# A change to a kernel

A Trainium2 kernel in raw Bass. Each change is traced through the code before it is run; then its result is given, and at the end why.

## The inputs

From the reference program:

~~~python
kernel_name = 'mk_dlrm_tower_d1_rec_r8_7f6306'
~~~

The reference program's inputs, by name, type and shape:

~~~text
r_dense_features: float32 [512, 128]
ids: int32 [512, 26]
tbl_0: float32 [125000, 128]
tbl_1: float32 [1000, 128]
tbl_2: float32 [12500, 128]
tbl_3: float32 [12500, 128]
tbl_4: float32 [12500, 128]
tbl_5: float32 [1250, 128]
tbl_6: float32 [1000, 128]
tbl_7: float32 [12500, 128]
tbl_8: float32 [12500, 128]
tbl_9: float32 [1250, 128]
tbl_10: float32 [12500, 128]
tbl_11: float32 [12500, 128]
tbl_12: float32 [1250, 128]
tbl_13: float32 [12500, 128]
tbl_14: float32 [1000, 128]
tbl_15: float32 [1250, 128]
tbl_16: float32 [1250, 128]
tbl_17: float32 [1250, 128]
tbl_18: float32 [1000, 128]
tbl_19: float32 [1000, 128]
tbl_20: float32 [1000, 128]
tbl_21: float32 [1000, 128]
tbl_22: float32 [1000, 128]
tbl_23: float32 [1250, 128]
tbl_24: float32 [1250, 128]
tbl_25: float32 [1250, 128]
W_top1: float32 [607, 512]
b_top1: float32 [512]
W_top2: float32 [512, 256]
b_top2: float32 [256]
W_top3: float32 [256, 1]
~~~

## The kernel

This version passes the check below.

~~~python
from contextlib import ExitStack
import concourse.bass as bass
from concourse import mybir
F32 = mybir.dt.float32
I32 = mybir.dt.int32
U32 = mybir.dt.uint32
F32R = mybir.dt.float32r
ALU = mybir.AluOpType
ACT = mybir.ActivationFunctionType
P = 128
B = 512
D = 128
F = 26
N = F + 1
TILES = B // P
H1, H2 = 512, 256
QUAD = 32
QUADS = P // QUAD
BLOCKS = P // QUADS
CHUNKS = 4
FIRST_R, LAST_R = 16, 20
REPEAT = LAST_R - FIRST_R + 1
ROWS = N + REPEAT
UNDER = [(0, 0, 4, 21, ROWS), (1, 0, 4, 16, ROWS), (2, 0, 2, 25, ROWS), (2, 2, 4, 10, ROWS), (3, 0, 4, 12, ROWS)]
OVER = [(0, 0, 4, 0, 21), (1, 0, 4, 4, 21), (2, 0, 2, 8, 21), (2, 2, 4, 21, 10), (3, 0, 4, 23, 10)]
TABLE_ROWS = [125000, 1000, 12500, 12500, 12500, 1250, 1000, 12500, 12500, 1250, 12500, 12500, 1250,
              12500, 1000, 1250, 1250, 1250, 1000, 1000, 1000, 1000, 1000, 1250, 1250, 1250]
LOOKED_UP = 11
TP = 125
SPREAD = 112
by_size = sorted(range(F), key=lambda f: TABLE_ROWS[f])
LOOKUPS = by_size[:LOOKED_UP]
GATHERED = by_size[LOOKED_UP:]
SLOT_TABLE = [None] + GATHERED + LOOKUPS
TURNED = 1 + len(GATHERED)
NBLK = [TABLE_ROWS[f] // TP for f in LOOKUPS]
MAX_BLOCKS = max(NBLK)
SIZES = sorted(set(NBLK))
RAW = 3
PARTS = 2
HOT = 16
BY_SCALAR = 2
PER_COMPARE = 4
SUMS = 4
FIRST_HOT = [sum(NBLK[:j]) for j in range(LOOKED_UP)]
BY_VECTOR = [n - BY_SCALAR for n in NBLK]
assert all(TABLE_ROWS[f] % TP == 0 for f in LOOKUPS)
PER_GROUP = 4
GROUPS = [list(range(a, a + PER_GROUP)) for a in range(0, TURNED, PER_GROUP)]
assert TURNED == FIRST_R
NG = len(GROUPS)
TURNS = [(t, g) for t in range(TILES) for g in range(NG)]
QUARTERS = H1 // P
PER_BANK = QUARTERS // 2
HALVES = 2
HALF = BLOCKS // HALVES
PAIRS = P // 2
KEEP = 2
AHEAD = 1
LAST_GATE = LOOKED_UP
IDS_PARTS = [(1, 2), (2, 4), (4, LOOKED_UP)]
WEIGHTS_AFTER = 6
LAYER1 = QUARTERS * (1 + CHUNKS)
LOOK_TURNS = [(step, n) for n in range(LOOKED_UP) for step in ("look", "turn")]
TENSOR_STEPS = LOOK_TURNS + [
    ("products", 0), ("turn", 11), ("products", 1), ("turn", 12), ("layer1", 0), ("turn", 13), ("products", 2),
    ("turn", 14), ("layer1", 1), ("turn", 15), ("products", 3), ("layer2", 0), ("layer1", 2), ("layer2", 1),
    ("layer3", 0), ("layer2", 2), ("layer3", 1), ("layer1", 3), ("layer3", 2), ("layer2", 3), ("layer3", 3),
]
VECTOR_STEPS = [
    ("weights", 0), ("products", 0), ("turn", 11), ("products", 1), ("turn", 12), ("turn", 13), ("products", 2),
    ("turn", 14), ("turn", 15), ("products", 3), ("layer3", 0), ("layer3", 1), ("layer3", 2), ("layer3", 3),
]
SCALAR_STEPS = [
    ("products", 0), ("products", 1), ("layer1", 0), ("products", 2), ("layer1", 1), ("layer2", 0),
    ("products", 3), ("layer1", 2), ("layer2", 1), ("layer2", 2), ("layer1", 3), ("layer2", 3),
]
def product_rows():
    held = {}
    for k, c0, c1, m, rows in UNDER + OVER:
        for c in range(c0, c1):
            for n in range(rows):
                held[c, QUAD * k + n] = (n if n < N else n - N + FIRST_R, m + c - c0)
    where, seen = {}, set()
    for at, (n, m) in sorted(held.items()):
        if n != m and (min(n, m), max(n, m)) not in seen:
            seen.add((min(n, m), max(n, m)))
            where[at] = (n, m)
    assert len(seen) == N * (N - 1) // 2
    return where
def dlrm_tower(nc, dense, idx_rows, ids_look, tables, w1, w2, small, out):
    with ExitStack() as ctx:
        def sb(name, shape, dt=F32):
            return ctx.enter_context(nc.sbuf_tensor(name, shape, dt))
        def psum(name, shape):
            return ctx.enter_context(nc.psum_tensor(name, shape, F32))
        def sem(name):
            return ctx.enter_context(nc.semaphore(name))
        idx = sb("idx", [P, TILES, F], I32)
        dense_rows = sb("dense_rows", [P, TILES, D])
        vecs = sb("vecs", [P, KEEP, TURNED - 1, D])
        vecs_t = sb("vecs_t", [P, TILES, PAIRS, ROWS, 2])
        dense_t = sb("dense_t", [P, TILES, P])
        ident = sb("ident", [P, P])
        w1_sb = sb("w1_sb", [P, 2 + CHUNKS, H1])
        w2_sb = sb("w2_sb", [P, H1 // P, H2])
        small_sb = sb("small_sb", [P, 8])
        b1_col, b2_col, w3_col = small_sb[:, 0:4], small_sb[:, 4:6], small_sb[:, 6:8]
        prods = sb("prods", [P, 2, CHUNKS, P])
        h1 = sb("h1", [P, 2, H1 // P, P])
        h2 = sb("h2", [P, 2, H2 // P, P])
        ids_all = sb("ids_all", [P, LOOKED_UP, B], I32)
        ids_row = sb("ids_row", [1, B], I32)
        ids_row_f = sb("ids_row_f", [1, B], F32R)
        ones = sb("ones", [1, P], F32R)
        row_of = sb("row_of", [P, len(SIZES), MAX_BLOCKS])
        table = sb("table", [P, RAW, MAX_BLOCKS, D])
        table_hi = sb("table_hi", [P, PARTS, MAX_BLOCKS, D], F32R)
        table_lo = sb("table_lo", [P, PARTS, MAX_BLOCKS, D], F32R)
        one_hot = sb("one_hot", [P, HOT, B], F32R)
        distance = sb("distance", [P, BY_SCALAR, B])
        one = sb("one", [P, 1])
        warm = sb("warm", [P, 1])
        y_sb = distance[0:1, 0, :]
        turned = [psum(f"turned{i}", [P, PER_GROUP, P]) for i in range(2)]
        gram = [psum(f"gram{i}", [P, HALVES, 512]) for i in range(2)]
        gram_cols = [g[:, :, 0:N * HALF].rearrange("p h (m b) -> p h m b", b=HALF) for g in gram]
        looked_up = [g[:, h, :] for h in range(HALVES) for g in gram]
        h1_ps = [psum(f"h1_ps{i}", [P, H1 // P, P]) for i in range(2)]
        h2_ps = [turned[o][:, 0, :] for o in range(2)]
        y_ps = gram[0][0:1, 0, 0:P]
        ids_for_dve = h1_ps[0][:].rearrange("p o r -> p (o r)")
        ids_for_act = looked_up[SUMS - 1]
        rows_ps = h1_ps[1][:, 2, 0:len(SIZES) * MAX_BLOCKS].rearrange("p (i c) -> p i c", c=MAX_BLOCKS)
        idx_in = sem("idx_in")
        dense_in = sem("dense_in")
        w_in = sem("w_in")
        row_in = sem("row_in")
        ones_ok = sem("ones_ok")
        row_f_ok = sem("row_f_ok")
        ids_ps_ok = sem("ids_ps_ok")
        ids_in = [sem(f"ids_in{i}") for i in range(len(IDS_PARTS))]
        table_in = [sem(f"table_in{i}") for i in range(RAW)]
        rows_ok = sem("rows_ok")
        hi_ok = sem("hi_ok")
        lo_ok = sem("lo_ok")
        rows_ps_ok = sem("rows_ps_ok")
        one_ok = sem("one_ok")
        hot_dve = sem("hot_dve")
        hot_act = sem("hot_act")
        distance_ok = sem("distance_ok")
        hot_used = sem("hot_used")
        look_out = sem("look_out")
        gathered = [[sem(f"gathered{t}_{g}") for g in range(NG)] for t in range(TILES)]
        ident_zero = sem("ident_zero")
        ident_ok = sem("ident_ok")
        w_dense_ok = sem("w_dense_ok")
        turned_ok = sem("turned_ok")
        slots_act = sem("slots_act")
        slots_dve = sem("slots_dve")
        gram_ok = sem("gram_ok")
        prods_dve = sem("prods_dve")
        prods_act = sem("prods_act")
        h1_ok = sem("h1_ok")
        h1_out = sem("h1_out")
        h2_ok = sem("h2_ok")
        h2_out = sem("h2_out")
        y_ok = sem("y_ok")
        y_out = sem("y_out")
        stored = sem("stored")
        BY_ENGINE = (QUADS // 2) * (len(UNDER) + len(OVER))
        def looked(j):
            return FIRST_HOT[j] + NBLK[j]
        def outs(first, n):
            return sum(2 if i % NG == 0 else 1 for i in range(first, n + 1))
        def turn_is_out(engine, n):
            if n < LOOKED_UP:
                engine.wait_ge(slots_act, outs(0, n))
            else:
                engine.wait_ge(slots_dve, outs(LOOKED_UP, n))
        def load_table(engine, j):
            f = LOOKUPS[j]
            rows = tables[f].rearrange("(p c) d -> p c d", p=TP)
            if j >= RAW:
                engine.wait_ge(lo_ok, j - RAW + 1)
            for a, b in [(0, SPREAD), (SPREAD, TP)]:
                engine.dma_start(table[a:b, j % RAW, 0:NBLK[j], :], rows[a:b]).then_inc(table_in[j % RAW], 16)
        def copy_slots(engine, copy, done, n):
            t, g = TURNS[n]
            engine.wait_ge(turned_ok, n + 1)
            slots = GROUPS[g]
            src = turned[n % 2][:].rearrange("d s (r x) -> d s r x", x=2)
            if g == 0:
                copy(dense_t[:, t, :], turned[n % 2][:, 0, :]).then_inc(done, 1)
            copy(vecs_t[:, t, :, slots[0]:slots[-1] + 1, :].rearrange("d r s x -> d s r x"),
                 src[:, 0:len(slots)]).then_inc(done, 1)
        def copy_products(engine, copy, done, t, quads):
            engine.wait_ge(gram_ok, t + 1)
            if t >= 2:
                engine.wait_ge(h1_ok, 2 * (t - 1))
            def move(q, k, c0, c1, m, rows):
                src = gram_cols[t % 2][QUAD * q:QUAD * q + rows, :, m:m + c1 - c0, :]
                dst = prods[QUAD * k:QUAD * k + rows, t % 2, c0:c1, QUAD * q:QUAD * (q + 1)]
                return copy(dst.rearrange("p c (h b) -> p c h b", h=HALVES), src.rearrange("p h c b -> p c h b"))
            for q in quads:
                for part in UNDER:
                    move(q, *part).then_inc(done, 1)
            for i, q in enumerate(quads):
                for n, part in enumerate(OVER):
                    engine.wait_ge(done, BY_ENGINE * t + len(UNDER) * i + n + 1)
                    move(q, *part).then_inc(done, 1)
        block = ctx.enter_context(nc.Block())
        @block.sync
        def _(sp):
            def load_ids(i):
                a, b = IDS_PARTS[i]
                sp.dma_start(ids_all[:, a:b, :].rearrange("p j b -> p (j b)"),
                             ids_look[0:1, a * B:b * B].to_broadcast([P, (b - a) * B])).then_inc(ids_in[i], 16)
            sp.dma_start(idx[:], idx_rows).then_inc(idx_in, 16)
            sp.dma_start(ids_row[:], ids_look[0:1, 0:B]).then_inc(row_in, 16)
            load_ids(0)
            load_table(sp, 1)
            sp.dma_start(dense_rows[:], dense).then_inc(dense_in, 16)
            load_ids(1)
            load_table(sp, 2)
            load_ids(2)
            for j in range(3, LOOKED_UP):
                load_table(sp, j)
                if j == WEIGHTS_AFTER:
                    sp.dma_start(w1_sb[:], w1).then_inc(w_in, 16)
                    sp.dma_start(w2_sb[:], w2).then_inc(w_in, 16)
                    sp.dma_start(small_sb[:], small).then_inc(w_in, 16)
            sp.wait_ge(y_out, TILES)
            sp.dma_start(out.rearrange("b o -> o b"), y_sb).then_inc(stored, 16)
            sp.wait_ge(stored, 16)
        @block.gpsimd
        def _(pool):
            def gather(t, g):
                n = NG * t + g
                if n > AHEAD:
                    pool.wait_ge(turned_ok, min(n - AHEAD, LAST_GATE))
                for s in GROUPS[g]:
                    if s:
                        f = SLOT_TABLE[s]
                        nc.gpsimd.indirect_dma_start(
                            out=vecs[:, t % KEEP, s - 1, :], out_offset=None, in_=tables[f],
                            in_offset=bass.IndirectOffsetOnAxis(
                                ap=idx[:, t, f:f + 1].bitcast(U32), axis=0),
                        ).then_inc(gathered[t][g], 16)
            for i, nb in enumerate(SIZES):
                nc.gpsimd.iota(row_of[:, i, 0:nb], pattern=[[1, nb]], base=0, channel_multiplier=nb,
                               allow_small_or_imprecise_dtypes=True).then_inc(rows_ok, 1)
            nc.gpsimd.memset(ident[:], 0.0).then_inc(ident_zero, 1)
            pool.wait_ge(ident_zero, 1)
            nc.gpsimd.affine_select(out=ident[:], in_=ident[:], compare_op=ALU.not_equal, fill=1.0, base=0,
                                    pattern=[[-1, P]], channel_multiplier=1).then_inc(ident_ok, 1)
            pool.wait_ge(idx_in, 16)
            for t, g in TURNS:
                gather(t, g)
        @block.tensor
        def _(pe):
            def layer1(t, n):
                o, c = divmod(n, 1 + CHUNKS)
                if n == 0:
                    pe.wait_ge(prods_dve, BY_ENGINE * (t + 1))
                    pe.wait_ge(prods_act, BY_ENGINE * (t + 1))
                    if t == 0:
                        pe.wait_ge(w_in, 48)
                        pe.wait_ge(w_dense_ok, 1)
                if n % (LAYER1 // 2) == 0 and t >= 1:
                    pe.wait_ge(h1_out, QUARTERS * (t - 1) + o + PER_BANK)
                cols = slice(o * P, (o + 1) * P)
                to = h1_ps[o // PER_BANK][:, o % PER_BANK, :]
                if c == 0:
                    nc.tensor.matmul(to, w1_sb[:, 0, cols], dense_t[:, t, :], start=True, stop=False)
                elif n % (LAYER1 // 2) < LAYER1 // 2 - 1:
                    nc.tensor.matmul(to, w1_sb[:, 1 + c, cols], prods[:, t % 2, c - 1, :], start=False,
                                     stop=(c == CHUNKS))
                else:
                    nc.tensor.matmul(to, w1_sb[:, 1 + c, cols], prods[:, t % 2, c - 1, :], start=False,
                                     stop=True).then_inc(h1_ok, 1)
            def mlp1(t):
                for n in range(LAYER1):
                    layer1(t, n)
            def mlp2(t):
                if t >= 1:
                    pe.wait_ge(h2_out, 2 * t)
                for half in range(2):
                    for o in range(H2 // P):
                        for c in range(PER_BANK * half, PER_BANK * (half + 1)):
                            if o == 0:
                                pe.wait_ge(h1_out, QUARTERS * t + c + 1)
                            mm = nc.tensor.matmul(h2_ps[o], w2_sb[:, c, o * P:(o + 1) * P], h1[:, t % 2, c, :],
                                                  start=(c == 0), stop=(c == H1 // P - 1))
                        if half == 1:
                            mm.then_inc(h2_ok, 1)
            def mlp3(t):
                if t == 0:
                    pe.wait_ge(prods_dve, BY_ENGINE * 3)
                    pe.wait_ge(prods_act, BY_ENGINE * 3)
                if t >= 1:
                    pe.wait_ge(y_out, t)
                for c in range(H2 // P):
                    pe.wait_ge(h2_out, 2 * t + c + 1)
                    mm = nc.tensor.matmul(y_ps, w3_col[:, c:c + 1], h2[:, t % 2, c, :],
                                          start=(c == 0), stop=(c == H2 // P - 1))
                mm.then_inc(y_ok, 1)
            def turn(n):
                t, g = TURNS[n]
                slots = GROUPS[g]
                if n == 0:
                    pe.wait_ge(ident_ok, 1)
                    pe.wait_ge(dense_in, 16)
                pe.wait_ge(gathered[t][g], 16 * sum(s > 0 for s in slots))
                if n >= 2:
                    turn_is_out(pe, n - 2)
                for i, s in enumerate(slots):
                    mm = nc.tensor.transpose(turned[n % 2][:, i, :],
                                             vecs[:, t % KEEP, s - 1, :] if s else dense_rows[:, t, :], ident[:])
                mm.then_inc(turned_ok, 1)
            def look_up(j):
                if j >= SUMS:
                    pe.wait_ge(look_out, j - SUMS + 1)
                pe.wait_ge(hi_ok, j + 1)
                for c in range(NBLK[j]):
                    k = FIRST_HOT[j] + c
                    if c < BY_VECTOR[j]:
                        pe.wait_ge(hot_dve, sum(BY_VECTOR[:j]) + c + 1)
                    else:
                        pe.wait_ge(hot_act, BY_SCALAR * j + c - BY_VECTOR[j] + 1)
                    nc.tensor.matmul(looked_up[j % SUMS], table_hi[0:TP, j % PARTS, c, :], one_hot[0:TP, k % HOT, :],
                                     start=(c == 0), stop=False)
                pe.wait_ge(lo_ok, j + 1)
                for c in range(NBLK[j]):
                    k = FIRST_HOT[j] + c
                    nc.tensor.matmul(looked_up[j % SUMS], table_lo[0:TP, j % PARTS, c, :], one_hot[0:TP, k % HOT, :],
                                     start=False, stop=(c == NBLK[j] - 1)).then_inc(hot_used, 1)
            def products(t):
                turn_is_out(pe, min(NG * (t + 1), LOOKED_UP) - 1)
                turn_is_out(pe, NG * (t + 1) - 1)
                if t == 0:
                    pe.wait_ge(look_out, LOOKED_UP)
                if t >= 2:
                    pe.wait_ge(prods_dve, BY_ENGINE * (t - 1))
                    pe.wait_ge(prods_act, BY_ENGINE * (t - 1))
                for blk in range(BLOCKS):
                    for q in range(QUADS):
                        r = QUAD * q + blk
                        x = vecs_t[:, t, r // 2, :, r % 2]
                        mm = nc.tensor.matmul(
                            gram_cols[t % 2][QUAD * q:QUAD * q + ROWS, blk // HALF, :, blk % HALF],
                            x[:, 0:ROWS], x[:, 0:N], start=True, stop=True)
                mm.then_inc(gram_ok, 1)
            pe.wait_ge(ones_ok, 1)
            pe.wait_ge(row_f_ok, 1)
            for ids in (ids_for_dve, ids_for_act):
                nc.tensor.matmul(ids, ones[:], ids_row_f[:], start=True, stop=True).then_inc(ids_ps_ok, 1)
            for step, i in TENSOR_STEPS:
                if step == "turn":
                    turn(i)
                elif step == "look":
                    look_up(i)
                elif step == "products":
                    products(i)
                elif step == "layer1":
                    mlp1(i)
                elif step == "layer2":
                    mlp2(i)
                else:
                    mlp3(i)
        @block.vector
        def _(dve):
            def copy_y(t):
                dve.wait_ge(y_ok, t + 1)
                nc.vector.tensor_copy(y_sb[:, t * P:(t + 1) * P], y_ps).then_inc(y_out, 1)
            def make_one_hot(j):
                for i, (a, b) in enumerate(IDS_PARTS):
                    if j == a:
                        dve.wait_ge(ids_in[i], 16)
                if j == 0:
                    dve.wait_ge(ids_ps_ok, 1)
                c = 0
                while c < BY_VECTOR[j]:
                    k = FIRST_HOT[j] + c
                    n = min(PER_COMPARE, BY_VECTOR[j] - c, HOT - k % HOT)
                    if k + n > HOT:
                        dve.wait_ge(hot_used, k + n - HOT)
                    ids = ids_for_dve[0:TP, :].unsqueeze(1) if j == 0 else ids_all[0:TP, j:j + 1, :]
                    rows = (row_of if j == 0 else rows_ps)[0:TP, SIZES.index(NBLK[j]), c:c + n].unsqueeze(2)
                    nc.vector.tensor_tensor(one_hot[0:TP, k % HOT:k % HOT + n, :], ids.to_broadcast([TP, n, B]),
                                            rows.to_broadcast([TP, n, B]), ALU.is_equal).then_inc(hot_dve, n)
                    c += n
            def split_table(j):
                dve.wait_ge(hi_ok, j + 1)
                if j >= PARTS:
                    dve.wait_ge(hot_used, looked(j - PARTS))
                nc.vector.tensor_tensor(table_lo[0:TP, j % PARTS, 0:NBLK[j], :], table[0:TP, j % RAW, 0:NBLK[j], :],
                                        table_hi[0:TP, j % PARTS, 0:NBLK[j], :].bitcast(F32),
                                        ALU.subtract).then_inc(lo_ok, 1)
            nc.vector.memset(one[:], 1.0).then_inc(one_ok, 1)
            dve.wait_ge(one_ok, 1)
            nc.vector.tensor_copy(ones[:], one[0:1, :].to_broadcast([1, P])).then_inc(ones_ok, 1)
            dve.wait_ge(rows_ok, len(SIZES))
            for i, nb in enumerate(SIZES):
                nc.vector.tensor_copy(rows_ps[0:TP, i, 0:nb], row_of[0:TP, i, 0:nb]).then_inc(rows_ps_ok, 1)
            dve.wait_ge(rows_ps_ok, len(SIZES))
            for j in range(LOOKED_UP):
                make_one_hot(j)
                split_table(j)
            for step, i in VECTOR_STEPS:
                if step == "turn":
                    copy_slots(dve, nc.vector.tensor_copy, slots_dve, i)
                elif step == "products":
                    copy_products(dve, nc.vector.tensor_copy, prods_dve, i, [0, 1])
                elif step == "weights":
                    dve.wait_ge(w_in, 48)
                    nc.vector.tensor_tensor(w1_sb[:, 0, :], w1_sb[:, 0, :], w1_sb[:, 1, :], ALU.add)\
                        .then_inc(w_dense_ok, 1)
                else:
                    copy_y(i)
        @block.scalar
        def _(act):
            def relu1(t):
                if t == 0:
                    act.wait_ge(w_in, 48)
                if t >= 2:
                    act.wait_ge(h2_ok, 2 * (t - 1))
                for o in range(H1 // P):
                    if o % PER_BANK == 0:
                        act.wait_ge(h1_ok, 2 * t + o // PER_BANK + 1)
                    nc.scalar.activation(h1[:, t % 2, o, :], h1_ps[o // PER_BANK][:, o % PER_BANK, :], ACT.Relu,
                                         bias=b1_col[:, o:o + 1]).then_inc(h1_out, 1)
            def relu2(t):
                if t >= 2:
                    act.wait_ge(y_ok, t - 1)
                for o in range(H2 // P):
                    act.wait_ge(h2_ok, 2 * t + o + 1)
                    nc.scalar.activation(h2[:, t % 2, o, :], h2_ps[o], ACT.Relu,
                                         bias=b2_col[:, o:o + 1]).then_inc(h2_out, 1)
            def table_hi_part(j):
                act.wait_ge(table_in[j % RAW], 32 * (j // RAW + 1))
                if j >= PARTS:
                    act.wait_ge(hot_used, looked(j - PARTS))
                nc.scalar.copy(table_hi[0:TP, j % PARTS, 0:NBLK[j], :], table[0:TP, j % RAW, 0:NBLK[j], :])\
                    .then_inc(hi_ok, 1)
            def slots_of_lookup(j):
                act.wait_ge(hot_used, looked(j))
                s = TURNED + j
                again = s + N - FIRST_R if s <= LAST_R else s
                slots = vecs_t[:, :, :, s:again + 1:N - FIRST_R, :].rearrange("p t r s x -> p s (t r) x")
                sums = looked_up[j % SUMS].rearrange("p (s r x) -> p s r x", s=1, x=2)
                nc.scalar.copy(slots, sums.to_broadcast(slots.shape)).then_inc(look_out, 1)
            def make_one_hot_blocks(j):
                if j == 0:
                    act.wait_ge(rows_ok, len(SIZES))
                    act.wait_ge(ids_ps_ok, 2)
                for i, (a, b) in enumerate(IDS_PARTS):
                    if j == a:
                        act.wait_ge(ids_in[i], 16)
                for i in range(BY_SCALAR):
                    c = BY_VECTOR[j] + i
                    if j:
                        act.wait_ge(hot_act, BY_SCALAR * (j - 1) + i + 1)
                    at = row_of[0:TP, SIZES.index(NBLK[j]), c:c + 1]
                    ids = ids_all[0:TP, j, :] if j else ids_for_act[0:TP, :]
                    nc.scalar.activation(distance[0:TP, i, :], ids, ACT.Square, bias=at,
                                         scale=-1.0).then_inc(distance_ok, 1)
                for i in range(BY_SCALAR):
                    k = FIRST_HOT[j] + BY_VECTOR[j] + i
                    act.wait_ge(distance_ok, BY_SCALAR * j + i + 1)
                    if k >= HOT:
                        act.wait_ge(hot_used, k - HOT + 1)
                    nc.scalar.activation(one_hot[0:TP, k % HOT, :], distance[0:TP, i, :], ACT.Relu, bias=one[0:TP],
                                         scale=-1.0).then_inc(hot_act, 1)
            act.wait_ge(one_ok, 1)
            nc.scalar.activation(warm[:], one[:], ACT.Relu)
            load_table(act, 0)
            act.wait_ge(row_in, 16)
            nc.scalar.copy(ids_row_f[:], ids_row[:]).then_inc(row_f_ok, 1)
            for j in range(PARTS):
                table_hi_part(j)
                make_one_hot_blocks(j)
            for j in range(LOOKED_UP):
                slots_of_lookup(j)
                if j + PARTS < LOOKED_UP:
                    table_hi_part(j + PARTS)
                    make_one_hot_blocks(j + PARTS)
                copy_slots(act, nc.scalar.copy, slots_act, j)
            for step, t in SCALAR_STEPS:
                if step == "products":
                    copy_products(act, nc.scalar.copy, prods_act, t, [2, 3])
                elif step == "layer1":
                    relu1(t)
                else:
                    relu2(t)
def kernel(**inputs):
    import numpy as np
    import concourse.bacc as bacc
    from concourse.bass_utils import run_bass_kernel_spmd
    nc = bacc.Bacc("TRN2", target_bir_lowering=False, num_devices=1)
    arrays = {}
    def given(name, a):
        a = np.ascontiguousarray(a)
        arrays[name] = a
        return nc.dram_tensor(name, a.shape, mybir.dt.from_np(a.dtype), kind="ExternalInput").ap()
    w = np.asarray(inputs["W_top1"])
    w1 = np.zeros((P, 2 + CHUNKS, H1), w.dtype)
    w1[:, 0] = w[0:D]
    w1[:, 1] = w[w.shape[0] - D:]
    number = {}
    for n in range(N):
        for m in range(n + 1, N):
            number[n, m] = len(number)
    feature = [0] + [1 + f for f in SLOT_TABLE[1:]]
    for (c, p), pair in product_rows().items():
        w1[p, 2 + c] = w[D + number[tuple(sorted(feature[s] for s in pair))]]
    w2 = np.asarray(inputs["W_top2"]).reshape(H1 // P, P, H2).transpose(1, 0, 2)
    cols = [np.asarray(inputs[k]).reshape(-1, P).T for k in ("b_top1", "b_top2", "W_top3")]
    ids = np.asarray(inputs["ids"])
    dense = given("dense", np.asarray(inputs["r_dense_features"]).reshape(TILES, P, D).transpose(1, 0, 2))
    idx_rows = given("idx_rows", ids.reshape(TILES, P, F).transpose(1, 0, 2))
    ids_look = given("ids_look", ids.T[LOOKUPS].reshape(1, LOOKED_UP * B))
    tables = [given(f"tbl_{f}", inputs[f"tbl_{f}"]) for f in range(F)]
    w1 = given("w1", w1)
    w2 = given("w2", w2)
    small = given("small", np.concatenate(cols, axis=1))
    out = nc.dram_tensor("y", (B, 1), F32, kind="ExternalOutput").ap()
    dlrm_tower(nc, dense, idx_rows, ids_look, tables, w1, w2, small, out)
    r = run_bass_kernel_spmd(nc, [arrays], core_ids=[0])
    return r.results[0]["y"]
~~~

## The check

Each version is built for the chip and then run in the instruction-level simulator with its race detector on. The run must end, and the outputs must be finite and agree with the reference within bounds. A version can fail by a data race, a semaphore race, a deadlock, NaN or inf, wrong values, a read of memory that it has not written, or a refusal by the build. The simulator fills memory that was never written with NaN and refuses most reads of bytes that still belong to an earlier tile.

## Change 1, to the kernel above

~~~diff
--- before.py
+++ after.py
@@ -72,8 +72,8 @@
     ("turn", 14), ("turn", 15), ("products", 3), ("layer3", 0), ("layer3", 1), ("layer3", 2), ("layer3", 3),
 ]
 SCALAR_STEPS = [
-    ("products", 0), ("products", 1), ("layer1", 0), ("products", 2), ("layer1", 1), ("layer2", 0),
-    ("products", 3), ("layer1", 2), ("layer2", 1), ("layer2", 2), ("layer1", 3), ("layer2", 3),
+    ("busy", range(6)), ("products", 0), ("busy", range(6, 8)), ("products", 1), ("layer1", 0), ("products", 2), ("layer1", 1),
+    ("layer2", 0), ("products", 3), ("layer1", 2), ("layer2", 1), ("layer2", 2), ("layer1", 3), ("layer2", 3),
 ]
 def product_rows():
     held = {}
@@ -472,6 +472,11 @@
                         act.wait_ge(hot_used, k - HOT + 1)
                     nc.scalar.activation(one_hot[0:TP, k % HOT, :], distance[0:TP, i, :], ACT.Relu, bias=one[0:TP],
                                          scale=-1.0).then_inc(hot_act, 1)
+            def stay_busy(ks):
+                for k in ks:
+                    part = (table_hi, table_lo)[k // 4]
+                    nc.scalar.activation(part[:, k % 2, k // 2 % 2 * 4:k // 2 % 2 * 4 + 4, :],
+                                         ids_all[:, LOOKED_UP - 1, :].rearrange("p (c d) -> p c d", c=4), ACT.Relu)
             act.wait_ge(one_ok, 1)
             nc.scalar.activation(warm[:], one[:], ACT.Relu)
             load_table(act, 0)
@@ -487,7 +492,9 @@
                     make_one_hot_blocks(j + PARTS)
                 copy_slots(act, nc.scalar.copy, slots_act, j)
             for step, t in SCALAR_STEPS:
-                if step == "products":
+                if step == "busy":
+                    stay_busy(t)
+                elif step == "products":
                     copy_products(act, nc.scalar.copy, prods_act, t, [2, 3])
                 elif step == "layer1":
                     relu1(t)
~~~

### Trace

1. The hunks, in order.
   - Hunk one: `SCALAR_STEPS` gains `("busy", range(6))` before `("products", 0)` and `("busy", range(6, 8))` after it. The other twelve entries keep their order.
   - Hunk two: a new helper `stay_busy(ks)` in the scalar block. It issues one ScalarE activation per k, writes a four-block slice of `table_hi` or `table_lo`, reads `ids_all[:, LOOKED_UP - 1, :]`, and has no wait and no `then_inc`.
   - Hunk three: the step loop calls `stay_busy(t)` for "busy"; "products" becomes an `elif`.
   No PSUM bank and no semaphore is touched by the new code.

2. Step table and dispatch. `for step, t in SCALAR_STEPS` unpacks `("busy", range(6))` into a string and a range, and `stay_busy(t)` iterates it. The first call gives k = 0..5, the second k = 6, 7. The remaining entries fall to "products", "layer1" and the final else as before, so `relu2` does not receive a range. `TENSOR_STEPS` and `VECTOR_STEPS` are separate lists, unchanged. This hunk is sound Python.

3. Indices of the writes. The sizes: eight tables have 1000 rows and three of 1250 follow, so `NBLK` is eight 8s and three 10s, `MAX_BLOCKS` is 10, and both buffers are [128, 2, 10, 128].
   - k = 0: table_hi, slot 0, blocks 0:4.
   - k = 1: table_hi, slot 1, blocks 0:4.
   - k = 2: `k // 2 % 2 * 4` = 4, slot 0, blocks 4:8.
   - k = 3: slot 1, blocks 4:8.
   - k = 4: `k // 4` = 1, table_lo, slot 0, blocks 0:4.
   - k = 5: table_lo, slot 1, blocks 0:4.
   - k = 6 and 7: table_lo, slots 0 and 1, blocks 4:8.
   The highest block is 7, below 10. All eight regions are disjoint, so no pair of new instructions writes the same bytes, and their lack of waits among themselves leaves no write-after-write hazard.

4. Shapes and operand rules. The output is [128, 4, 128]. The input `ids_all[:, 10, :]` is [128, 512], rearranged with c=4 into [128, 4, 128]. They match. Is an int32 input legal for an activation here? `make_one_hot_blocks` already feeds `ids_all[0:TP, j, :]`, int32, to a Square activation. Is an F32R output legal? The Relu into `one_hot` writes F32R, and `nc.scalar.copy` writes F32R `table_hi`; `table_lo` has the same dtype and lives in SBUF, which ScalarE may write. The default bias with Relu appears in `nc.scalar.activation(warm[:], one[:], ACT.Relu)` on all 128 partitions. Relu is in every table set according to the Trainium skill (ScalarE: Activation LUTs), so a load cannot pick a missing function. Nothing here gives the build a reason to refuse.

5. Is the input written before it is read? Sync's `load_ids(2)` fills `ids_all[:, 4:11, :]` on all P partitions, since the source is `to_broadcast([P, ...])`, and increments `ids_in[2]` by 16. ScalarE runs `make_one_hot_blocks(4)`, where `j == a` holds for a = 4, and executes `act.wait_ge(ids_in[i], 16)`. That is the only DMA on that semaphore, so 16 means everything landed. Partitions 125..127 are thus covered too, although earlier compute reads only 0:TP. No writer of `ids_all` comes later. VectorE reads it in `make_one_hot(10)`, read against read.

6. Does TensorE still read `table_hi` or `table_lo` when k = 0 starts? ScalarE order just before the busy step is, for j = 10, `slots_of_lookup(10)` then `copy_slots(act, ..., 10)`. The former waits `act.wait_ge(hot_used, looked(10))`, with looked(10) = 84 + 10 = 94. Each lo matmul of `look_up` adds one: 8·8 + 3·10 = 94 in total, so the wait needs the last lo matmul of j = 10. Those matmuls are the last readers of `table_lo`. The hi matmuls of j = 10 precede them on TensorE, and the Trainium skill's TensorE page has matmuls start and complete in program order, so they are finished as well. Slot 1 was last used by j = 9, earlier still. Any weight loading pulled ahead only makes the read sooner. The 94th increment closes the TensorE side.

7. VectorE touches both buffers in `split_table`: it reads `table_hi` and writes `table_lo`. Could `split_table(10)` or (9) be open? It ends with `.then_inc(lo_ok, 1)`, and TensorE executes `pe.wait_ge(lo_ok, j + 1)`, which for j = 10 is 11, before its lo matmuls. VectorE is the only incrementer and is strict FIFO; 11 increments are all there are. The chain split_table(10) → lo_ok 11 → lo matmuls → hot_used 94 → ScalarE is complete. After `split_table(10)` VectorE uses, in SBUF, `w1_sb`, `vecs_t`, `dense_t`, `prods`, `y_sb`, none of it in the tables.

8. ScalarE's own earlier writes: `table_hi_part(10)` wrote slot 0 and `table_hi_part(9)` slot 1. These are write-after-write partners of k = 0..3 on one engine. `hi_ok` reaches 11 only after part 10; TensorE waits `hi_ok >= 11` in `look_up(10)`; hot_used 94 follows. The ordering runs through semaphores and does not lean on issue order.

9. Does anything consume the overwritten bytes afterwards? The TensorE steps after `("turn", 10)` are products, turns 11 to 15 and layers, which read `vecs_t`, `prods`, `w1_sb`, `w2_sb`, `dense_t`, `h1`, `h2`. `look_up` is never called again. `y_sb` is a view of `distance`, a different tensor. DMA table loads write `table`, not hi or lo. So ids in dead buffers cannot reach the output, and their values are finite non-negative integers.

10. Neighbours and semaphores. Before k = 0 stands copy_slots(10), reading `turned[0]` and writing `vecs_t`; after k = 5 stands `copy_products(..., 0)`, waiting `gram_ok >= 1`, which TensorE raises without needing a busy instruction. k = 6, 7 sit between products 0 and products 1, whose waits on `prods_act` count only its own moves: `BY_ENGINE` = 2·10 = 20 per t, unchanged by increment-free instructions. Nothing waits on the new work, so no cycle forms. The writes at the queue have no later reader needing a signal, as with `warm`.

11. Weighing. The riskiest new access is k = 4, the ScalarE write to `table_lo` slot 0, which TensorE read last for j = 10; `act.wait_ge(hot_used, looked(j))` with 94 closes it, and the same line, through `lo_ok` and `hi_ok`, closes the VectorE and ScalarE pairs. Ranges, dtypes and the input's writer all check out. No fault was found on any schedule, so the forecast is that the version ends with correct values.

Verdict before the run: it passes the check (chance of passing: 96 in 100).

### Result

The version passed the check. It also gave the right result on a Trainium2 chip.

## Why change 1 passed

A near version failed with a data race:

~~~text
RaceCondition: Single-core race (core 0)
READ(vecs_t) without proper synchronization with prior op WRITE(vecs_t) which is Activation instruction #81, but this READ is only synchronized with Activation instructions through #80.
Prior Instruction I-1823 : ACT TensorCopy wait:S[hot_used]>=84 out=[dt.float32@vecs_t_set+50:[[16384, 128], [64, 256], [1, 2]]] in=[dt.float32@gram1_set:[[1024, 128], [1, 512]]]  update:S[look_out]++1
Current Instruction I-1830 : ACT Activation out=[dt.float32@distance_set+512:[[1024, 128], [1, 512]]] in=[dt.float32@vecs_t_set:[[16384, 128], [1, 512]], 0, 1, 0] func=ActivationFunctionType.Relu 
~~~

From that version to this one:

~~~diff
--- before.py
+++ after.py
@@ -73,5 +73,5 @@
 ]
 SCALAR_STEPS = [
-    ("busy", 6), ("products", 0), ("busy", 2), ("products", 1), ("layer1", 0), ("products", 2), ("layer1", 1),
+    ("busy", range(6)), ("products", 0), ("busy", range(6, 8)), ("products", 1), ("layer1", 0), ("products", 2), ("layer1", 1),
     ("layer2", 0), ("products", 3), ("layer1", 2), ("layer2", 1), ("layer2", 2), ("layer1", 3), ("layer2", 3),
 ]
@@ -473,8 +473,9 @@
                     nc.scalar.activation(one_hot[0:TP, k % HOT, :], distance[0:TP, i, :], ACT.Relu, bias=one[0:TP],
                                          scale=-1.0).then_inc(hot_act, 1)
-            def stay_busy(n):
-                for _ in range(n):
-                    nc.scalar.activation(distance[:, 1, :], vecs_t[:, 0, 0:B // 64, :, :].rearrange(
-                        "p r s x -> p (r s x)"), ACT.Relu)
+            def stay_busy(ks):
+                for k in ks:
+                    part = (table_hi, table_lo)[k // 4]
+                    nc.scalar.activation(part[:, k % 2, k // 2 % 2 * 4:k // 2 % 2 * 4 + 4, :],
+                                         ids_all[:, LOOKED_UP - 1, :].rearrange("p (c d) -> p c d", c=4), ACT.Relu)
             act.wait_ge(one_ok, 1)
             nc.scalar.activation(warm[:], one[:], ACT.Relu)
~~~

The added Relu activations carry no wait and no `then_inc`, so every buffer they touch must already be settled.

The near version broke this on its input. It read `vecs_t[:, 0, 0:B // 64, :, :]`, 512 floats per partition. I-1823 is `slots_of_lookup(9)`: its wait is 84 = looked(9), and its offset 50 is slot 25 times 2, inside that range. Nothing makes ScalarE wait for this copy's completion before I-1830. The message states the deciding rule: the read is synchronized only through Activation instruction #80, while the write is #81. Order on one queue did not count as completion.

This version reads `ids_all[:, LOOKED_UP - 1, :]`. DMA wrote it, and ScalarE passed `act.wait_ge(ids_in[i], 16)` at j = 4.

The outputs are the riskier part, because three engines used `table_hi` and `table_lo`. `act.wait_ge(hot_used, looked(j))` at j = 10 waits for 94, the last low-part matmul. That matmul follows `pe.wait_ge(lo_ok, j + 1)`, and `split_table(10)` follows `dve.wait_ge(hi_ok, j + 1)`. The chain therefore covers the TensorE reads, VectorE's reads and writes, and ScalarE's own earlier writes. The eight new slices are disjoint, and nothing reads them later.

The trace in hindsight. The forecast was right. Steps 5 to 8 decided it: step 5 closes the input through `ids_in[2]`, and steps 6 to 8 close both output buffers through hot_used 94, `lo_ok` 11 and `hi_ok` 11. Step 3 supplies the disjoint slices.

The recount agrees: eight 8s and three 10s give 94, `BY_ENGINE` is 20, and k = 7 ends at block 7 of 10.

Step 9's list of later TensorE reads is short: the turns also read `vecs`, `dense_rows` and `ident`, and the last layer reads `w3_col`. None of these is a table buffer, so the conclusion stands.

The result settles that the builder accepts the int32 input with the F32R output. The chip run gave the right result as well.

To carry over. When filler instructions without waits are added to an engine other than TensorE, check that each earlier conflicting access to a buffer they read or write is already covered by a completed semaphore wait on that engine or, for that engine's own accesses, by a wait or an explicit drain, its own recent writes included. Also check that their outputs do not overlap and have no later reader, and that any later write to their outputs or inputs is ordered after them by a wait or an explicit drain.
